# A change to a kernel

A Trainium2 kernel in raw Bass. Each change is traced through the code before it is run; then its result is given, and at the end why.

## The inputs

The reference program's inputs, by name, type and shape:

~~~text
x: float32 [8, 512, 256]
ctx_1024: float32 [8, 512, 256]
mask_Bx1xSxS2_ik1: int32 [8, 1, 512, 512]
L0_attn_ln_w: float32 [256]
L0_attn_ln_b: float32 [256]
L0_attn_in_proj_w: float32 [1288, 256]
L0_attn_conv_w: float32 [768, 4]
L0_attn_conv_b: float32 [768]
L0_attn_dt_bias: float32 [8]
L0_attn_A_log: float32 [8]
L0_attn_D: float32 [8]
L0_attn_norm_w: float32 [512]
L0_attn_out_proj_w: float32 [256, 512]
L0_xattn_adj: float32 [512, 512]
L0_xattn_Wq: float32 [256, 256]
L0_xattn_bq: float32 [256]
L0_xattn_Wk: float32 [256, 256]
L0_xattn_bk: float32 [256]
L0_xattn_Wv: float32 [256, 256]
L0_xattn_bv: float32 [256]
L0_xattn_Wo: float32 [256, 256]
L0_xattn_bo: float32 [256]
L0_ffn_tile_sigs: float32 [8, 32]
L0_ffn_W: float32 [8, 256, 256]
L0_ffn_b: float32 [8, 256]
~~~

## The kernel

This version passes the check below. Parts that the changes do not touch are left out, as marked.

~~~python
from contextlib import ExitStack
import numpy as np
import concourse.bass as bass
from concourse import mybir
F32 = mybir.dt.float32
F32R = mybir.dt.float32r
I32 = mybir.dt.int32
U32 = mybir.dt.uint32
ALU = mybir.AluOpType
ACT = mybir.ActivationFunctionType
AX = mybir.AxisListType
P = 128
B, S, E = 8, 512, 256
C = S // P
KE = E // P
DI, DS, NH, HD, DC = 512, 128, 8, 64, 4
KI = DI // P
CT = (DI + 2 * DS) // P
TAPS = DC - 1
AH, AD = 16, 16
HG = 4
G = AH // HG
VW = 17
VT = 32
UNITS = C * AH
GROUPS = C * G
HP = AH // 2
PRE = 3
RING = 4
LAG = 3
PV = HG + LAG
OUT = AH + LAG
EVAC_DVE = (1, 5, 7, 11, 15)
NT = 8
PD = 32
EPS = 1e-5
MASKED = -1e30
SEG = 32
SEGS = S // SEG + NT
BLOCKS = SEGS * SEG // P
PAIRS = BLOCKS * B // 2
ROW = B * E
LAST = B - 1
AHEAD = 4
PAIR = [(k, n) for k in range(AHEAD) for n in range(B // 2 - 1)] + [(k, B // 2 - 1) for k in range(AHEAD)] + [(k, n) for k in range(AHEAD, BLOCKS) for n in range(B // 2)]
ROWS = [[(k, j) for j in range(B - 1)] for k in range(AHEAD)] + [[(k, B - 1) for k in range(AHEAD)]] + [[(k, j) for j in range(B)] for k in range(AHEAD, BLOCKS)]
SUMMED = [max(i for i, (kk, n) in enumerate(PAIR) if kk == k) + 1 for k in range(BLOCKS)]
STATS_IN = 4
PLACED_IN = 2
PLACE_AT = (0, 4, 14, 16)
STATS_AT = [(g, (2 * n, 2 * n + 1)) for g in range(STATS_IN, AHEAD) for n in range(B // 2)] + [(None, None)] * 10 + [(AHEAD, range(AHEAD))] + [
    (g, (2 * n, 2 * n + 1)) for g in range(AHEAD + 1, BLOCKS + 1) for n in range(B // 2)]
def rows_of(i):
    k, n = PAIR[i]
    return k + 1 if k >= AHEAD else AHEAD if n == B // 2 - 1 else k
RT = dict(slot=P, first=NT, seg_at=S // SEG, seg=SEGS, before=NT * NT, block_at=BLOCKS - 1, blk=BLOCKS, blk_slot=BLOCKS, pos1=C)
CONV_ORDER = (4, 5, 0, 1, 2, 3)
ROUTE_B = B - 2
ONCE = {"cwb": 0, "prep": 0, "rload": ROUTE_B, "r0": ROUTE_B, "r1": ROUTE_B, "r2": ROUTE_B, "r3": ROUTE_B, **{k: LAST for k in ("fw", "fb", "fg", "fs", "fr", "fl")}}
def conv_split(b):
    return ((4, 3), (5, 0, 1, 2)) if b == 0 else ((4, 0, 2, 3), (5, 1))
TICKS = 20
STAGES = {
# ... lines 64 to 102 left out
FIRST = {
# ... lines 104 to 142 left out
    ("q1", 3): {"pe": 405, "act": 382}, ("q2", 3): {"pe": 540, "act": 517}, ("qsplit", 3): {"dve": 835, "sp": 667}, ("qin", 3): {"sp": 915},
    ("cwb",): {"dve": -1913}, ("prep",): {"dve": -1887}, ("rload",): {"sp": 775}, ("r0",): {"act": -2570},
    ("r1",): {"pe": -2260, "dve": -1430}, ("r2",): {"pe": 1685, "dve": -45}, ("r3",): {"pe": 200, "dve": -1425},
}
STAGES.update({("fw",): {"sp": 690}, ("fb",): {"pool": 600}})
STAGES.update({("fg", k): {"pool": tick} for k, tick in enumerate((800, 830, 810, 820))})
STAGES.update({("fs", k, n): {"dve": 960 + 80 * k + 20 * n} for k in range(STATS_IN) for n in range(B // 2)})
STAGES.update({("fr", k): {"pool": 1025 + 80 * k} for k in range(STATS_IN)})
STAGES.update({("fl", k, j): {"act": (1000, 1120)[k] + 20 * j} for k in range(PLACED_IN) for j in range(P // SEG)})
FINAL = {
    ("xq", 2): {"dve": 290, "pool": 940}, ("q1", 2): {"pe": 300, "act": 300}, ("q2", 2): {"pe": 330, "act": 330}, ("qsplit", 2): {"dve": 360, "sp": 365},
    ("qin", 2): {"sp": 370}, ("xq", 3): {"dve": 430, "pool": 1120}, ("q1", 3): {"pe": 440, "act": 440}, ("q2", 3): {"pe": 480, "act": 480},
    ("qsplit", 3): {"dve": 520, "sp": 525}, ("qin", 3): {"sp": 530},
# ... lines 156 to 158 left out
LEAD = 96
SLOTS = LEAD + B * UNITS + 16
F_AT = SLOTS - 13
F_PACE = 3
def pairs_at(s_, ahead):
    i, r = divmod(s_ - F_AT + ahead, F_PACE)
    return [i] * (r == 0 and 0 <= i < PAIRS)
def pairs_left(ahead):
    return range((SLOTS - 1 - F_AT + ahead) // F_PACE + 1, PAIRS)
# ... lines 168 to 186 left out
WHEN = schedule()
M_BANKS = 2
S_BANKS = 3
M_TILES = {}
# ... lines 191 to 200 left out
def build(nc, t):
    ctx = ExitStack()
    with ctx:
        def sb(name, shape, dt=F32):
            return ctx.enter_context(nc.sbuf_tensor(name, shape, dt))
        def sem(name):
            return ctx.enter_context(nc.semaphore(name))
        q_d = nc.dram_tensor("q_d", (B, C, 2, E, P), F32, kind="Internal").ap()
        k_d = nc.dram_tensor("k_d", (B, 2, E, S), F32, kind="Internal").ap()
        x2_early = nc.dram_tensor("x2_early", (S, LAST * E), F32, kind="Internal").ap()
        x2_late = nc.dram_tensor("x2_late", (S, E), F32, kind="Internal").ap()
        ident = sb("ident", [P, P])
        triu = sb("triu", [P, P])
        stril = sb("stril", [P, P], F32R)
        ones = sb("ones", [P, P])
        nhalf = sb("nhalf", [P, 8])
        proj = sb("proj", [P, KE * CT * P + KE * DI + PRE * (DC - 1 + S)])
# ... lines 218 to 233 left out
        st, mv, ve, rs = sb("st", [P, C, 6]), sb("mv", [P, C, 2]), sb("ve", [P, C, 2]), sb("rs", [P, C, 2])
        xnr = sb("xnr", [P, 2, C, E])
        xn, xr = xnr[:, 0, :, :], xnr[:, 1, :, :]
        x1, xq = sb("x1", [P, C, E]), xr
# ... lines 238 to 246 left out
        L = sb("L", [P, NH, P])
# ... lines 248 to 253 left out
        ti, yg = sb("ti", [P, NH, HD]), sb("yg", [P, NH, HD])
        ygT = sb("ygT", [P, KI, P])
        tap = ygT
        state = sb("state", [P, NH, HD])
        sdec = state
        ss, se, rr = sb("ss", [P, 1]), sb("se", [P, 1]), sb("rr", [P, 1])
        st2, mv2, ve2, r2 = sb("st2", [P, 6]), sb("mv2", [P, 2]), sb("ve2", [P, 1]), sb("r2", [P, 1])
        kf = zt
        kp = sb("kp", [P, 2, KE, S], F32R)
        xqT, qf = sb("xqT", [P, KE, P]), sb("qf", [P, KE, P])
        qp = sb("qp", [P, 2, KE, P], F32R)
        vas = [sb(f"va_{i}", [P, C, AH, VW]) for i in range(2)]
        ams = [sb(f"am_{i}", [P, C, S]) for i in range(2)]
        q_st = sb("q_st", [P, 2, AH, P], F32R)
        k_st = sb("k_st", [P, HP, S], F32R)
        T = sb("T", [P, RING, S])
        nmx = sb("nmx", [P, RING])
        PT = sb("PT", [P, 2, HG, C, P])
# ... lines 272 to 275 left out
        row_of, expert_of = sb("row_of", [P, BLOCKS], I32), sb("expert_of", [P, BLOCKS], I32)
# ... lines 277 to 280 left out
        x_f = [kp[:, :, :, :].rearrange("p o k s -> p (o k s)").bitcast(F32), xnr[:, :, :, :].rearrange("p o c e -> p (o c e)"),
               xc[:, :, :].rearrange("p c s -> p (c s)")[:, 0:ROW], xio[:, :, :].rearrange("p i n -> p (i n)"),
               flat[:, 0:ROW], flat[:, ROW:2 * ROW]]
# ... lines 284 to 288 left out
        st_f, mv_f = small[:, :, 0:6 * B], small[:, :, 6 * B:8 * B]
        ve_f, r_f = small[:, :, 8 * B:9 * B], small[:, :, 9 * B:10 * B]
        pm = [ctx.enter_context(nc.psum_tensor(f"pm{i}", [P, 512], F32)) for i in range(M_BANKS)]
        ps = [ctx.enter_context(nc.psum_tensor(f"ps{i}", [P, 512], F32)) for i in range(S_BANKS)]
        pt = [ctx.enter_context(nc.psum_tensor(f"pt{i}", [P, 512], F32)) for i in range(2)]
        po = ctx.enter_context(nc.psum_tensor("po", [P, 512], F32))
# ... lines 295 to 298 left out
        PER = dict(
            pre_copied=CT,
            x_loaded=16, ctx_loaded=16, mask_loaded0=16, mask_loaded1=16, stats=C, mean_var=C, var_eps=2, rstd=1, normed=C, ln_x=C, residual=1,
            conv_pool=0, tap_product=0, conv_dve=0, tanh=CT, silu=CT, z_tanh=C, dt_step=12, dt_exp=1, dt_series=2, dt_ready=4, gram_masked=C, decay_mask=2 * C, L=2 * C,
            weights=C, x_dt=C, x_decayed=C - 1, x_D=C, y_inter=C - 1, y_gated=C, sumsq=C, meansq=C, gate_rstd=C, state_decayed=C - 2,
            stats2=C, mean_var2=C, var_eps2=C, rstd2=C, query_normed=C, x1_bias=C, k_high=2, k_low=2, q_biased=C, q_high=C, q_low=C,
            v_half=2, mask_bias=C, score_bias=16, k_out=16 * 4, q_out=16 * 4 * C,
            k_in0=16 * 8, k_in1=16 * 8, k_in2=16 * 8, k_in3=16 * 8, q_in0=16 * 16, q_in1=16 * 16, score=UNITS, row_max=UNITS, probs=UNITS, turned=UNITS, evac_act=C * (AH - len(EVAC_DVE)), evac_dve=C * len(EVAC_DVE),
            pv=GROUPS, sums_out=C, sums_turned=C, recip=C, heads_normed=C,
            x2_out0=16 * 2, x2_out1=16 * 2)
        sems = {n: sem(n) for n in PER}
        def at(name, b, k):
            return max(b * PER[name] + k, 0)
        def tile(name, b):
            return M_TILES.get((name, b), 0)
        def bank(name, b):
            return pm[tile(name, b) % M_BANKS]
        def full(name, b):
            return m_full[tile(name, b) % M_BANKS]
        def read(name, b):
            return m_read[tile(name, b) % M_BANKS]
        def latest(names, b):
            return max((n for n in names if (n, b) in M_TILES), key=lambda n: M_TILES[n, b], default=names[0])
        def full_at(name, b):
            return tile(name, b) // M_BANKS + 1 if b >= 0 else 0
        def read_at(name, b):
            return full_at(name, b)
        def free_at(name, b):
            return tile(name, b) // M_BANKS
        step = {n: sem(n) for n in (
            "f_signs", "f_routed", "f_onehot", "f_tables", "f_rows", "f_w", "f_placed", "f_b",
            "f_stats", "f_mean_var", "f_var_eps", "f_rstd", "f_normed", "f_turned", "f_copied", "f_product", "f_sum", "f_biased", "f_x2_late", "f_out")}
        f_in = [sem(f"f_in{k}") for k in range(BLOCKS)]
        f_in_late = [sem(f"f_in_late{k}") for k in range(BLOCKS)]
        route_loads = sem("route_loads")
        rcol, _n = {}, 0
        for _k, _w in RT.items():
            rcol[_k] = rt[:, _n:_n + _w]
            _n += _w
        tmp = kp[:, :, :, :].rearrange("p o k s -> p (o k s)").bitcast(F32)
        pos_e, sig_e = tmp[0:PD, 0:S], tmp[0:PD, S:S + NT]
        LEFT, RIGHT, OH, ST = 0, 800, 960, 1000
        def column(ap, n):
            return ap[:, :], t[n].rearrange("(k p) -> p k", p=P)
        def matrix(ap, n):
            return ap[:, :, :], t[n].rearrange("(k p) n -> p k n", p=P)
        def row(ap, n):
            return ap, t[n].partition_broadcast(P)
        sp_loads = [((ident[:, :], t["ident"]), ident_in), (matrix(wxbc, "wxbc"), w_in),
# ... lines 348 to 354 left out
        def total(which):
            return 16 * sum(1 for _, s_ in sp_loads + act_loads + kv_loads + more_loads if s_ is which)
        def unit(u):
            return u // AH, u % AH
        def evac_by(u):
            return "evac_dve" if u % AH in EVAC_DVE else "evac_act"
        def evac_at(u):
            return u // AH * (len(EVAC_DVE) if u % AH in EVAC_DVE else AH - len(EVAC_DVE)) + sum(1 for w in range(u % AH + 1) if (w in EVAC_DVE) == (u % AH in EVAC_DVE))
        def mt_order(mt):
            return CONV_ORDER.index(mt)
        def conv_by(mt, b):
            return "conv_pool" if mt in conv_split(b)[0] else "conv_dve"
        def conv_nth(mt, b):
            e = mt not in conv_split(b)[0]
            return sum(len(conv_split(i)[e]) for i in range(b)) + conv_split(b)[e].index(mt)
        def taps_at(mt, b, taps):
            return TAPS * conv_nth(mt, b) + taps if b >= 0 else 0
        with nc.allow_non_contiguous_dma("vectors of weights, once"), nc.Block() as block:
            @block.sync
            def _(sp):
                def load_x(b):
                    sp.dma_start(x_in[:, :, :], t["x"][b * S:(b + 1) * S, :].rearrange("(c p) e -> p c e", p=P)).then_inc(sems["x_loaded"], 16)
                def load_ctx(b):
                    sp.dma_start(ctx_in[:, :, :], t["ctxT"][b * E:(b + 1) * E, :].rearrange("(k p) s -> p k s", p=P)).then_inc(sems["ctx_loaded"], 16)
                def load_mask(b):
                    sp.dma_start(ams[b % 2][:, :, :].bitcast(I32), t["mask"][b * S:(b + 1) * S, :].rearrange("(c p) s -> p c s", p=P)).then_inc(sems[f"mask_loaded{b % 2}"], 16)
                def k_in(b, g):
                    for r, hl in enumerate((0, 1, 0, 1)):
                        src = k_d[b, hl, g * HG * AD:(g + 1) * HG * AD, :].rearrange("(n h d) s -> h d n s", h=2, d=AD)
                        for h in range(2):
                            sp.dma_start(k_st[(4 * h + r) * AD:(4 * h + r + 1) * AD, HG // 2 * g:HG // 2 * (g + 1), :].bitcast(F32),
                                         src[h]).then_inc(sems[f"k_in{g}"], 16)
                def q_in(b, c):
                    for r, hl in enumerate((0, 0, 1, 1)):
                        src = q_d[b, c, hl].rearrange("(n h d) s -> h d n s", h=2, d=AD)
                        for h in range(2):
                            sp.dma_start(q_st[(4 * h + r) * AD:(4 * h + r + 1) * AD, c % 2, :, :].rearrange("p (n h) i -> p h n i", h=2)[:, h, :, :].bitcast(F32), src[h]).then_inc(sems[f"q_in{c % 2}"], 16)
# ... lines 392 to 399 left out
                def m(stg, b):
# ... lines 401 to 439 left out
                        q_in(b, c)
                    if k == "op":
                        q = stg[1]
                        sp.wait_ge(read(stg, b), read_at(stg, b))
                        if b < LAST:
                            sp.dma_start(x2_early[q * P:(q + 1) * P, b * E:(b + 1) * E], x1[:, q, :]).then_inc(sems[f"x2_out{q % 2}"], 16)
                        else:
                            sp.dma_start(x2_late[q * P:(q + 1) * P, :], x1[:, q, :]).then_inc(step["f_x2_late"], 16)
                    if k == "fw":
                        last = latest([("bc", i) for i in range(CT)] + [("z", c) for c in range(C)], b)
                        sp.wait_ge(full(last, b), full_at(last, b))
                        sp.wait_ge(sems["conv_dve"], TAPS * sum(len(conv_split(i)[1]) for i in range(B)))
                        sp.wait_ge(sems["conv_pool"], TAPS * sum(len(conv_split(i)[0]) for i in range(B)))
                        sp.dma_start(w_f, t["w_f"].rearrange("(k p) t e -> p k t e", p=P)).then_inc(step["f_w"], 16)
                for s_ in range(SLOTS):
# ... lines 455 to 458 left out
            def _(pe):
                def mm(out, lhsT, rhs, first, last):
                    return pe.matmul(out, lhsT, rhs, start=first, stop=last)
                def m(stg, b):
# ... lines 463 to 571 left out
                    if k == "o":
                        c = stg[1]
                        pe.wait_ge(read(("yT", c), b), free_at(("yT", c), b))
                        pe.wait_ge(sems["y_gated"], at("y_gated", b, c + 1))
                        for kt in range(KI):
                            ins = pe.transpose(bank(("yT", c), b)[:, kt * P:(kt + 1) * P], yg[:, :, :].rearrange("p h d -> p (h d)")[:, kt * P:(kt + 1) * P], ident[:, :])
# ... lines 578 to 636 left out
                def score(a, u):
                    qt, h = unit(u)
                    if h == 0:
                        pe.wait_ge(sems[f"q_in{qt % 2}"], at(f"q_in{qt % 2}", a, 16 * 8 * (qt // 2 + 1)))
                    if qt == 0 and h % HG == 0:
                        pe.wait_ge(sems[f"k_in{h // HG}"], at(f"k_in{h // HG}", a, 16 * 8))
                    pe.wait_ge(sems["row_max"], at("row_max", a, u + 1 - S_BANKS))
                    if a == 0 and u == 0:
                        pe.wait_ge(setup["zeros"], 4)
                    mm(ps[(a * UNITS + u) % S_BANKS][:, :], q_st[:, qt % 2, h, :], k_st[:, h // 2, :], True, True).then_inc(sems["score"], 1)
                def turn(a, u):
                    pe.wait_ge(sems["probs"], at("probs", a, u + 1))
                    pe.wait_ge(sems[evac_by(u - 2)], at(evac_by(u - 2), a, evac_at(u - 2)))
                    for kt in range(C):
                        ins = pe.transpose(pt[u % 2][:, kt * P:(kt + 1) * P], T[:, u % RING, kt * P:(kt + 1) * P], ident[:, :])
                    ins.then_inc(sems["turned"], 1)
# ... lines 653 to 670 left out
                def turn_out(a, qt):
                    pe.wait_ge(sems["sums_out"], at("sums_out", a, qt + 1))
                    for g in range(G):
                        ins = pe.transpose(po[:, g * P:(g + 1) * P], OTs[:, g * P:(g + 1) * P], ident[:, :])
                    ins.then_inc(sems["sums_turned"], 1)
                def pair(i):
                    pe.wait_ge(step["f_normed"], 2 * (i + 1))
                    pe.wait_ge(step["f_copied"], max(0, i - 1))
                    if i < 2:
                        pe.wait_ge(sems[evac_by(UNITS - 2 + i)], at(evac_by(UNITS - 2 + i), LAST, evac_at(UNITS - 2 + i)))
                    for q in range(2 * KE):
                        ins = pe.transpose(pt[i % 2][:, q * P:(q + 1) * P], n_f[:, i % 2, q * P:(q + 1) * P], ident[:, :])
                    ins.then_inc(step["f_turned"], 1)
                    if i:
                        product(i - 1)
                def product(i):
                    pe.wait_ge(step["f_placed"], P // SEG * (PAIR[i][0] + 1))
                    pe.wait_ge(step["f_copied"], i + 1)
                    pe.wait_ge(step["f_sum"], max(0, i - 1))
                    if i < 2:
                        pe.wait_ge(sems["row_max"], at("row_max", B, 0))
# ... lines 692 to 722 left out
            def _(act):
# ... lines 724 to 806 left out
                        act.wait_ge(sems["y_gated"], at("y_gated", b, c + 1))
# ... lines 808 to 841 left out
                def silu(b, mt):
                    act.wait_ge(sems[conv_by(mt, b)], taps_at(mt, b, TAPS))
                    act.wait_ge(sems["silu"], at("silu", b, mt_order(mt) - 1))
                    act.activation(th[:, mt_order(mt) % 2, :], xc[:, mt, :], ACT.Tanh).then_inc(sems["tanh"], 1)
                def evac(a, v):
                    n = v // HG
                    act.wait_ge(sems["turned"], at("turned", a, v + 1))
                    act.wait_ge(sems["pv"], at("pv", a, n - 1))
                    act.copy(PT[:, n % 2, v % HG, :, :].rearrange("p k i -> p (k i)"), pt[v % 2][:, :]).then_inc(sems["evac_act"], 1)
                def take_sums(a, qt):
                    act.wait_ge(sems["pv"], at("pv", a, G * (qt + 1)))
                    act.wait_ge(sems["sums_turned"], at("sums_turned", a, qt))
                    act.copy(OTs[:, :], po[:, :]).then_inc(sems["sums_out"], 1)
                def place(k, j):
# ... lines 856 to 859 left out
                    if j == 0 and k == 1:
                        act.wait_ge(sems["sumsq"], at("sumsq", B, 0))
                        act.wait_ge(sems["y_gated"], at("y_gated", B, 0))
                        act.wait_ge(sems["silu"], at("silu", B, 0))
                    if j == 0 and k == 2:
# ... lines 865 to 867 left out
                    if j == 0 and k >= AHEAD:
                        act.wait_ge(step["f_product"], SUMMED[k - AHEAD])
                    expert = act.value_load(seg_expert[0:1, P // SEG * k + j:P // SEG * k + j + 1], min_val=0, max_val=NT - 1)
                    act.copy(seg_w[k % AHEAD][:, j, :, :], w_f[:, :, bass.ds(expert, 1), :].rearrange("p k o e -> p k (o e)")).then_inc(step["f_placed"], 1)
                def copy_pair(i):
                    act.wait_ge(step["f_turned"], i + 1)
                    act.wait_ge(step["f_product"], max(0, i - 1))
                    act.copy(t_f[:, i % 2, :], pt[i % 2][:, :]).then_inc(step["f_copied"], 1)
                    for k in range(PLACED_IN, BLOCKS):
                        for j in range(P // SEG):
                            if i == PLACE_AT[k - PLACED_IN] + j // (1 + (k == AHEAD)):
                                place(k, j)
                def exp(a, u):
                    act.wait_ge(sems["row_max"], at("row_max", a, u + 1))
                    act.activation(T[:, u % RING, :], T[:, u % RING, :], ACT.Exp, bias=nmx[:, u % RING:u % RING + 1], scale=-1.0).then_inc(sems["probs"], 1)
# ... lines 883 to 899 left out
            def route(dve, stg, b):
                def then(ins):
                    ins.then_inc(step["f_routed"], 1)
                    routed[0] += 1
                    dve.wait_ge(step["f_routed"], routed[0])
                def view(at_, *shape):
                    n = int(np.prod(shape))
                    ap = tmp[:, at_:at_ + n]
                    return ap.rearrange("p (a b) -> p a b", b=shape[-1]) if len(shape) == 2 else ap
                def over(ap, shape, axis):
                    letters = {1: "p (o a) -> p o a", 2: "p (a o) -> p a o"}[axis]
                    return ap.rearrange(letters, o=1).broadcast_to(shape)
# ... lines 912 to 932 left out
                    then(dve.tensor_tensor(before, over(segs, [P, NT, NT], 1), rcol["before"].rearrange("p (a b) -> p a b", b=NT), ALU.mult))
# ... lines 934 to 959 left out
                if stg[0] == "r3":
# ... lines 961 to 963 left out
                    dve.wait_ge(read(stg, b), read_at(stg, b))
                    dve.tensor_copy(row_of[:, :], held).then_inc(step["f_rows"], 1)
            @block.vector
            def _(dve):
# ... lines 968 to 975 left out
                def m(stg, b):
                    k = stg[0]
                    if k == "cwb":
                        dve.wait_ge(consts, total(consts))
                        dve.tensor_scalar(cw[:, :, :], cw[:, :, :], 0.5, None, ALU.mult).then_inc(setup["dve"], 1)
                        dve.tensor_scalar(cb[:, :], cb[:, :], 0.5, None, ALU.mult).then_inc(setup["dve"], 1)
                    if k == "prep":
                        dve.wait_ge(more_consts, total(more_consts))
                        dve.tensor_scalar(bq[:, :], bq[:, :], AD ** -0.5, None, ALU.mult).then_inc(setup["scaled"], 1)
                        dve.tensor_copy(stril[:, :], sq[:, 0:P]).then_inc(setup["scaled"], 1)
                        for kt in range(KI):
# ... lines 987 to 998 left out
                    if k == "ln1":
                        dve.wait_ge(sems["x_loaded"], at("x_loaded", b, 16))
                        for c in range(C):
                            dve.bn_stats(st[:, c, :], x_in[:, c, :]).then_inc(sems["stats"], 1)
                        dve.wait_ge(sems["ln_x"], at("ln_x", b, 0))
                        for c in range(C):
                            dve.wait_ge(sems["stats"], at("stats", b, c + 1))
                            dve.bn_aggr(mv[:, c, :], st[:, c, :]).then_inc(sems["mean_var"], 1)
                        dve.wait_ge(sems["mean_var"], at("mean_var", b, C))
                        dve.tensor_scalar(ve[:, :, 0:1], mv[:, :, 1:2], EPS, None, ALU.add).then_inc(sems["var_eps"], 1)
                        dve.tensor_scalar(ve[:, :, 1:2], mv[:, :, 1:2], 1.0 + EPS, EPS * EPS, ALU.mult, ALU.add).then_inc(sems["var_eps"], 1)
                    if k == "ln2":
                        dve.wait_ge(sems["rstd"], at("rstd", b, 1))
# ... lines 1012 to 1026 left out
                        def step(ins):
                            ins.then_inc(sems["dt_step"], 1)
# ... lines 1029 to 1032 left out
                    if stg == ("dt2", 0):
                        dve.wait_ge(sems["dt_exp"], at("dt_exp", b, 1))
                        dve.tensor_scalar(r, e, 2.0, None, ALU.add).then_inc(sems["dt_step"], 1)
                        dve.wait_ge(sems["dt_step"], at("dt_step", b, 3))
                        dve.reciprocal(y, r).then_inc(sems["dt_step"], 1)
                        dve.wait_ge(sems["dt_step"], at("dt_step", b, 4))
                        dve.tensor_tensor(y, y, e, ALU.mult).then_inc(sems["dt_step"], 1)
                    if stg == ("dt2", 1):
                        dve.wait_ge(sems["dt_step"], at("dt_step", b, 5))
                        dve.tensor_tensor(y2, y, y, ALU.mult).then_inc(sems["dt_step"], 1)
                        dve.wait_ge(sems["dt_step"], at("dt_step", b, 6))
                        dve.tensor_scalar(acc, y2, 1.0 / 15, None, ALU.mult).then_inc(sems["dt_step"], 1)
                    if stg in (("dt2", 1), ("dt2", 2)):
                        for i, d in ((0, 13), (1, 11)) if stg[1] == 1 else ((2, 9), (3, 7), (4, 5)):
# ... lines 1047 to 1064 left out
                    if k == "z":
                        c = stg[1]
                        dve.wait_ge(sems["y_gated"], at("y_gated", b, c))
                        dve.wait_ge(sems["z_tanh"], at("z_tanh", b, c + 1))
                        dve.scalar_tensor_tensor(zs[:, :], zt[:, c % 2, :], 1.0, bank(stg, b)[:, :], ALU.add, ALU.mult).then_inc(read(stg, b), 1)
# ... lines 1070 to 1106 left out
                    if k == "inter":
                        if c:
                            dve.wait_ge(sems["y_gated"], at("y_gated", b, c))
                            dve.wait_ge(sems["x_D"], at("x_D", b, c + 1))
                            dve.wait_ge(full(("inter", c), b), full_at(("inter", c), b))
# ... lines 1112 to 1115 left out
                    if k == "intra":
                        if c:
                            dve.wait_ge(sems["y_inter"], at("y_inter", b, c))
                        else:
                            dve.wait_ge(sems["y_gated"], at("y_gated", b, 0))
                            dve.wait_ge(sems["x_D"], at("x_D", b, 1))
                        dve.wait_ge(full(("intra", c), b), full_at(("intra", c), b))
# ... lines 1123 to 1133 left out
                    if k == "gate":
# ... lines 1135 to 1141 left out
                        dve.wait_ge(read(("z", c), b), read_at(("z", c), b))
                        dve.tensor_tensor(yg[:, :, :], ti[:, :, :], zs[:, :].rearrange("p (h d) -> p h d", d=HD), ALU.mult).then_inc(sems["y_gated"], 1)
                    if k == "gate2":
                        c = stg[1]
                        dve.wait_ge(sems["gate_rstd"], at("gate_rstd", b, c))
                        dve.wait_ge(sems["sumsq"], at("sumsq", b, c + 1))
                        dve.tensor_scalar(se[:, :], ss[:, :], 0.25 / DI, EPS, ALU.mult, ALU.add).then_inc(sems["meansq"], 1)
                    if k == "x1":
                        c = stg[1]
# ... lines 1151 to 1155 left out
                        dve.wait_ge(sems[f"x2_out{c % 2}"], at(f"x2_out{c % 2}", b - 1, 16 * (c // 2 + 1)))
                        dve.scalar_tensor_tensor(x1[:, c, :], bank(("out", c), b)[:, 0:E], rr[:, 0:1], xr[:, c, :], ALU.mult, ALU.add).then_inc(read(("out", c), b), 1)
                        dve.wait_ge(read(("out", c), b), read_at(("out", c), b))
                        dve.bn_stats(st2[:, :], x1[:, c, :]).then_inc(sems["stats2"], 1)
                        dve.wait_ge(sems["stats2"], at("stats2", b, c + 1))
                        dve.bn_aggr(mv2[:, :], st2[:, :]).then_inc(sems["mean_var2"], 1)
                        dve.wait_ge(sems["mean_var2"], at("mean_var2", b, c + 1))
                        dve.tensor_scalar(ve2[:, :], mv2[:, 1:2], EPS, None, ALU.add).then_inc(sems["var_eps2"], 1)
                    if k == "xq":
                        c = stg[1]
                        dve.wait_ge(sems["rstd2"], at("rstd2", b, c + 1))
                        dve.tensor_scalar(xq[:, c, :], x1[:, c, :], mv2[:, 0:1], r2[:, 0:1], ALU.subtract, ALU.mult).then_inc(sems["query_normed"], 1)
                    if k == "silu":
                        silu(b, stg[1])
# ... lines 1170 to 1182 left out
                        dve.wait_ge(sems["q_biased"], at("q_biased", b, c + 1))
                        dve.wait_ge(read(("q", c), b), read_at(("q", c), b))
                        dve.tensor_copy(qp[:, 0, :, :], qf[:, :, :]).then_inc(sems["q_high"], 1)
                        dve.wait_ge(sems["q_high"], at("q_high", b, c + 1))
                        dve.tensor_tensor(qp[:, 1, :, :], qf[:, :, :], qp[:, 0, :, :].bitcast(F32), ALU.subtract).then_inc(sems["q_low"], 1)
                    if k == "fs":
                        stats(stg[1], (2 * stg[2], 2 * stg[2] + 1))
                    if k == "op":
                        q = stg[1]
                        dve.wait_ge(full(stg, b), full_at(stg, b))
                        dve.wait_ge(sems["x1_bias"], at("x1_bias", b, q + 1))
                        dve.tensor_tensor(x1[:, q, :], bank(stg, b)[:, 0:E], x1[:, q, :], ALU.add).then_inc(read(stg, b), 1)
                def stats(g, rows):
                    done = sum(len(ROWS[i]) for i in range(g))
                    for o, (k, j) in enumerate(ROWS[g]):
                        if o in rows:
                            if g != AHEAD and j == 0:
                                dve.wait_ge(f_in[k], 16)
                            if j == B - 1:
                                dve.wait_ge(f_in_late[k], 16)
                            dve.bn_stats(st_f[:, k, 6 * j:6 * (j + 1)], x_f[k][:, j * E:(j + 1) * E]).then_inc(step["f_stats"], 1)
                    for o, (k, j) in enumerate(ROWS[g]):
                        if o in rows:
                            dve.wait_ge(step["f_stats"], done + o + 1)
                            dve.bn_aggr(mv_f[:, k, 2 * j:2 * j + 2], st_f[:, k, 6 * j:6 * (j + 1)]).then_inc(step["f_mean_var"], 1)
                    if len(ROWS[g]) - 1 in rows:
                        dve.wait_ge(step["f_mean_var"], done + len(ROWS[g]))
                        var = mv_f[:, :, :].rearrange("p b (j o) -> p b j o", o=2)[:, :, :, 1:2]
                        ve = ve_f[:, :, :].rearrange("p b (j o) -> p b j o", o=1)
                        if g == AHEAD:
                            dve.tensor_scalar(ve[:, 0:AHEAD, B - 1, :], var[:, 0:AHEAD, B - 1, :], EPS, None, ALU.add).then_inc(step["f_var_eps"], 1)
                        else:
                            k, w = ROWS[g][0][0], len(ROWS[g])
                            dve.tensor_scalar(ve[:, k, 0:w, :], var[:, k, 0:w, :], EPS, None, ALU.add).then_inc(step["f_var_eps"], 1)
                def normalise(i):
                    k, n = PAIR[i]
                    dve.wait_ge(step["f_rstd"], rows_of(i) + 1)
                    dve.wait_ge(step["f_turned"], max(0, i - 1))
                    for j in (2 * n, 2 * n + 1):
                        dve.tensor_scalar(n_f[:, i % 2, j % 2 * E:(j % 2 + 1) * E], x_f[k][:, j * E:(j + 1) * E], mv_f[:, k, 2 * j:2 * j + 1], r_f[:, k, j:j + 1],
                                          ALU.subtract, ALU.mult).then_inc(step["f_normed"], 1)
                    g, part = (STATS_AT[i] if i < len(STATS_AT) else (None, None))
                    if g is not None:
                        stats(g, part)
                    if i >= 2:
                        add_product(i - 2)
                def add_product(i):
                    k, n = PAIR[i]
                    dve.wait_ge(step["f_biased"], i + 1)
                    dve.wait_ge(step["f_product"], i + 1)
                    two = x_f[k][:, 2 * n * E:2 * (n + 1) * E]
                    dve.tensor_tensor(two, ps[i % 2][:, :], two, ALU.add).then_inc(step["f_sum"], 1)
                def conv(b, mt):
                    src = pre[:, mt_order(mt) % PRE, :]
                    dve.wait_ge(read(("bc", mt), b), read_at(("bc", mt), b))
                    dve.wait_ge(sems["pre_copied"], at("pre_copied", b, mt_order(mt) + 1))
                    for j in range(DC - 1):
                        dve.wait_ge(sems["conv_dve"], taps_at(mt, b, j))
                        dve.scalar_tensor_tensor(xc[:, mt, :], src[:, j:j + S], cw[:, mt, j:j + 1], xc[:, mt, :], ALU.mult, ALU.add).then_inc(sems["conv_dve"], 1)
                def silu(b, mt):
                    i = mt_order(mt)
                    dve.wait_ge(sems["tanh"], at("tanh", b, i + 1))
                    dve.scalar_tensor_tensor(xc[:, mt, :], th[:, i % 2, :], 1.0, xc[:, mt, :], ALU.add, ALU.mult).then_inc(sems["silu"], 1)
                def take_max(a, u):
                    qt, h = unit(u)
                    if u == 0:
                        dve.wait_ge(sems["score_bias"], at("score_bias", a, 16))
                    dve.wait_ge(sems["turned"], at("turned", a, u + 1 - RING))
                    dve.wait_ge(sems["score"], at("score", a, u + 1))
                    dve.tensor_tensor_reduce(T[:, u % RING, :], ps[(a * UNITS + u) % S_BANKS][:, :], ams[a % 2][:, qt, :], -1.0, 3e38, ALU.add, ALU.min, nmx[:, u % RING:u % RING + 1]).then_inc(sems["row_max"], 1)
                def evac(a, v):
                    n = v // HG
                    dve.wait_ge(sems["turned"], at("turned", a, v + 1))
                    dve.wait_ge(sems["pv"], at("pv", a, n - 1))
                    dve.tensor_copy(PT[:, n % 2, v % HG, :, :].rearrange("p k i -> p (k i)"), pt[v % 2][:, :]).then_inc(sems["evac_dve"], 1)
                def norm_heads(a, qt):
                    dve.wait_ge(sems["sums_turned"], at("sums_turned", a, qt + 1))
                    if qt >= 2:
                        dve.wait_ge(full(("ot", qt - 2), a), full_at(("ot", qt - 2), a))
                    else:
                        dve.wait_ge(full(("ot", qt + 2), a - 1), full_at(("ot", qt + 2), a - 1))
                    po3 = po[:, :].rearrange("p (h v) -> p h v", h=AH)
                    dve.reciprocal(rden[:, :], po3[:, :, AD]).then_inc(sems["recip"], 1)
                    dve.wait_ge(sems["recip"], at("recip", a, qt + 1))
                    dve.tensor_tensor(On[:, qt % 2, :, :], po3[:, :, 0:AD], rden[:, :].rearrange("p (h o) -> p h o", o=1).broadcast_to([P, AH, AD]),
                                      ALU.mult).then_inc(sems["heads_normed"], 1)
# ... lines 1269 to 1287 left out
            def _(pool):
# ... lines 1289 to 1306 left out
                def m(stg, b):
# ... lines 1308 to 1310 left out
                    if k == "ln1":
                        pool.wait_ge(sems["var_eps"], at("var_eps", b, 2))
                        pool.tensor_tensor(rs[:, :, :].rearrange("p c k -> p (c k)"), ve[:, :, :].rearrange("p c k -> p (c k)"), nhalf[:, 0:2 * C], ALU.pow).then_inc(sems["rstd"], 1)
                    if k == "ln2r":
                        pool.wait_ge(sems["ln_x"], at("ln_x", b, C))
# ... lines 1316 to 1329 left out
                    if k == "gx":
                        c = stg[1]
                        pool.wait_ge(read(("xt", c), b), read_at(("xt", c), b))
                        if c:
                            pool.wait_ge(full(("intra", c - 1), b), full_at(("intra", c - 1), b))
                            pool.wait_ge(sems["y_gated"], at("y_gated", b, c))
                        else:
                            pool.wait_ge(full(("intra", C - 1), b - 1), full_at(("intra", C - 1), b - 1))
# ... lines 1338 to 1370 left out
                    if k == "fg":
                        k = stg[1]
                        if k == 0:
                            pool.wait_ge(step["f_rows"], 1)
                            for i in range(2):
                                pool.wait_ge(sems[f"x2_out{i}"], at(f"x2_out{i}", LAST, 0))
                            pool.wait_ge(sems["k_out"], at("k_out", b + 1, 0))
                        if k == 1:
                            pool.wait_ge(full(("xqT", C - 1), b), full_at(("xqT", C - 1), b))
                        if k == 2:
                            last = latest([("gb", C - 1), ("xt", C - 1), ("inter", C - 1)], b)
                            pool.wait_ge(full(last, b), full_at(last, b))
                        if k == 3:
                            last = latest([("k", 0), ("k", 1), ("v", 0), ("v", 1)], b)
# ... lines 1385 to 1388 left out
                    if k == "fb":
                        pool.wait_ge(read(("intra", C - 1), b), read_at(("intra", C - 1), b))
                        pool.wait_ge(full(("state", C - 2), b), full_at(("state", C - 2), b))
                        for i in range(BLOCKS):
                            pool.indirect_dma_start(b_f[:, i, :], None, t["b_f"], bass.IndirectOffsetOnAxis(expert_of[:, i:i + 1].bitcast(U32), 0),
                                                    bounds_check=NT - 1, oob_is_err=False).then_inc(step["f_b"], 16)
                    if k == "fr":
                        rstd(stg[1])
                    if k == "xq":
                        c = stg[1]
                        pool.wait_ge(sems["query_normed"], at("query_normed", b, c + 1))
                        pool.tensor_tensor(x1[:, c, :], x1[:, c, :], bob[:, :], ALU.add).then_inc(sems["x1_bias"], 1)
                def early(k):
                    pool.indirect_dma_start(x_f[k][:, 0:LAST * E], None, x2_early, bass.IndirectOffsetOnAxis(row_of[:, k:k + 1].bitcast(U32), 0),
                                            bounds_check=S - 1, oob_is_err=False).then_inc(f_in[k], 16)
                def rstd(g):
                    pool.wait_ge(step["f_var_eps"], g + 1)
                    if g == AHEAD:
                        pool.tensor_tensor(r_f[:, 0:AHEAD, B - 1:B], ve_f[:, 0:AHEAD, B - 1:B], nhalf[:, 0:AHEAD].rearrange("p (k o) -> p k o", o=1), ALU.pow).then_inc(step["f_rstd"], 1)
                    else:
                        k, w = ROWS[g][0][0], len(ROWS[g])
                        pool.tensor_tensor(r_f[:, k, 0:w], ve_f[:, k, 0:w], nhalf[:, 0:w], ALU.pow).then_inc(step["f_rstd"], 1)
                for s_ in range(SLOTS):
                    for stg, b in WHEN["pool"][s_]:
                        m(stg, b)
                def late(k):
                    pool.indirect_dma_start(x_f[k][:, LAST * E:ROW], None, x2_late, bass.IndirectOffsetOnAxis(row_of[:, k:k + 1].bitcast(U32), 0),
                                            bounds_check=S - 1, oob_is_err=False).then_inc(f_in_late[k], 16)
                def bias(i):
                    k, n = PAIR[i]
                    pool.wait_ge(step["f_normed"], 2 * (i + 1))
                    rows = x_f[k][:, 2 * n * E:2 * (n + 1) * E].rearrange("p (b e) -> p b e", e=E)
                    pool.tensor_tensor(rows, rows, b_f[:, k, :].rearrange("p (o e) -> p o e", o=1).broadcast_to([P, 2, E]), ALU.add).then_inc(step["f_biased"], 1)
                def scatter(k):
                    pool.wait_ge(step["f_sum"], SUMMED[k])
                    pool.indirect_dma_start(t["out"], bass.IndirectOffsetOnAxis(row_of[:, k:k + 1].bitcast(U32), 0), x_f[k], None,
                                            bounds_check=S - 1, oob_is_err=False).then_inc(step["f_out"], 16)
                pool.wait_ge(step["f_b"], 16 * BLOCKS)
                for i in range(PAIRS):
# ... lines 1428 to 1443 left out
def _positions():
    div = np.exp(np.arange(0, PD, 2, dtype=np.float32) * np.float32(-np.log(10000.0) / PD))
    ang = np.arange(S, dtype=np.float32)[:, None] * div
    pe = np.zeros((S, PD), np.float32)
    pe[:, 0::2], pe[:, 1::2] = np.sin(ang), np.cos(ang)
    return pe
def _route_table():
    p, t_ = np.arange(P), np.arange(NT)
    rows = dict(slot=np.arange(P), first=NT - t_, seg_at=SEG * np.arange(S // SEG), seg=np.arange(SEGS), before=(t_[None, :] < t_[:, None]).reshape(-1),
                block_at=P * np.arange(1, BLOCKS), blk=np.arange(BLOCKS), blk_slot=(P * np.arange(BLOCKS)[None, :] + p[:, None]) // SEG,
                pos1=P * np.arange(C)[None, :] + p[:, None] + 1)
    return np.concatenate([np.broadcast_to(rows[k], (P, w)) for k, w in RT.items()], 1).astype(np.float32)
def _arrays(x, ctx_1024, mask_Bx1xSxS2_ik1, **w):
    def lay(a):
        return np.ascontiguousarray(np.asarray(a))
# ... lines 1459 to 1474 left out
def kernel(**inputs):
    import concourse.bacc as bacc
    from concourse.bass_utils import run_bass_kernel_spmd
    nc = bacc.Bacc("TRN2", target_bir_lowering=False, num_devices=1)
    arrays = {f"in_{k}": v for k, v in _arrays(**inputs).items()}
    t = {k[3:]: nc.dram_tensor(k, v.shape, mybir.dt.from_np(v.dtype), kind="ExternalInput").ap() for k, v in arrays.items()}
    t["out"] = nc.dram_tensor("out", (S, ROW), F32, kind="ExternalOutput").ap()
    build(nc, t)
    r = run_bass_kernel_spmd(nc, [arrays], core_ids=[0])
    return np.ascontiguousarray(r.results[0]["out"].reshape(S, B, E).transpose(1, 0, 2))
~~~

## The check

Each version is built for the chip and then run in the instruction-level simulator with its race detector on. The run must end, and the outputs must be finite and agree with the reference within bounds. A version can fail by a data race, a semaphore race, a deadlock, NaN or inf, wrong values, a read of memory that it has not written, or a refusal by the build. The simulator fills memory that was never written with NaN and refuses most reads of bytes that still belong to an earlier tile.

## Change 1, to the kernel above

~~~diff
--- before.py
+++ after.py
@@ -146,7 +146,7 @@
 }
 STAGES.update({("fw",): {"sp": 690}, ("fb",): {"pool": 600}})
 STAGES.update({("fg", k): {"pool": tick} for k, tick in enumerate((800, 830, 810, 820))})
-STAGES.update({("fs", k, n): {"dve": 960 + 80 * k + 20 * n} for k in range(STATS_IN) for n in range(B // 2)})
+STAGES.update({("fs", k): {"dve": 1020 + 80 * k} for k in range(STATS_IN)})
 STAGES.update({("fr", k): {"pool": 1025 + 80 * k} for k in range(STATS_IN)})
 STAGES.update({("fl", k, j): {"act": (1000, 1120)[k] + 20 * j} for k in range(PLACED_IN) for j in range(P // SEG)})
 FINAL = {
@@ -208,6 +208,7 @@
         q_d = nc.dram_tensor("q_d", (B, C, 2, E, P), F32, kind="Internal").ap()
         k_d = nc.dram_tensor("k_d", (B, 2, E, S), F32, kind="Internal").ap()
         x2_early = nc.dram_tensor("x2_early", (S, LAST * E), F32, kind="Internal").ap()
+        mv_d = nc.dram_tensor("mv_d", (S, 2 * LAST), F32, kind="Internal").ap()
         x2_late = nc.dram_tensor("x2_late", (S, E), F32, kind="Internal").ap()
         ident = sb("ident", [P, P])
         triu = sb("triu", [P, P])
@@ -258,6 +259,7 @@
         sdec = state
         ss, se, rr = sb("ss", [P, 1]), sb("se", [P, 1]), sb("rr", [P, 1])
         st2, mv2, ve2, r2 = sb("st2", [P, 6]), sb("mv2", [P, 2]), sb("ve2", [P, 1]), sb("r2", [P, 1])
+        st3, mv3 = sb("st3", [P, 6]), sb("mv3", [P, C, 2])
         kf = zt
         kp = sb("kp", [P, 2, KE, S], F32R)
         xqT, qf = sb("xqT", [P, KE, P]), sb("qf", [P, KE, P])
@@ -305,7 +307,7 @@
             v_half=2, mask_bias=C, score_bias=16, k_out=16 * 4, q_out=16 * 4 * C,
             k_in0=16 * 8, k_in1=16 * 8, k_in2=16 * 8, k_in3=16 * 8, q_in0=16 * 16, q_in1=16 * 16, score=UNITS, row_max=UNITS, probs=UNITS, turned=UNITS, evac_act=C * (AH - len(EVAC_DVE)), evac_dve=C * len(EVAC_DVE),
             pv=GROUPS, sums_out=C, sums_turned=C, recip=C, heads_normed=C,
-            x2_out0=16 * 2, x2_out1=16 * 2)
+            x2_out0=16 * 2, x2_out1=16 * 2, stats3=C, mean_var3=C, mv_out=16)
         sems = {n: sem(n) for n in PER}
         def at(name, b, k):
             return max(b * PER[name] + k, 0)
@@ -329,6 +331,7 @@
             "f_signs", "f_routed", "f_onehot", "f_tables", "f_rows", "f_w", "f_placed", "f_b",
             "f_stats", "f_mean_var", "f_var_eps", "f_rstd", "f_normed", "f_turned", "f_copied", "f_product", "f_sum", "f_biased", "f_x2_late", "f_out")}
         f_in = [sem(f"f_in{k}") for k in range(BLOCKS)]
+        f_mv = [sem(f"f_mv{k}") for k in range(BLOCKS)]
         f_in_late = [sem(f"f_in_late{k}") for k in range(BLOCKS)]
         route_loads = sem("route_loads")
         rcol, _n = {}, 0
@@ -443,6 +446,9 @@
                         sp.wait_ge(read(stg, b), read_at(stg, b))
                         if b < LAST:
                             sp.dma_start(x2_early[q * P:(q + 1) * P, b * E:(b + 1) * E], x1[:, q, :]).then_inc(sems[f"x2_out{q % 2}"], 16)
+                            if q == C - 1:
+                                sp.wait_ge(sems["mean_var3"], at("mean_var3", b, C))
+                                sp.dma_start(mv_d.rearrange("(c p) n -> p c n", p=P)[:, :, 2 * b:2 * b + 2], mv3[:, :, :]).then_inc(sems["mv_out"], 16)
                         else:
                             sp.dma_start(x2_late[q * P:(q + 1) * P, :], x1[:, q, :]).then_inc(step["f_x2_late"], 16)
                     if k == "fw":
@@ -1186,34 +1192,40 @@
                         dve.wait_ge(sems["q_high"], at("q_high", b, c + 1))
                         dve.tensor_tensor(qp[:, 1, :, :], qf[:, :, :], qp[:, 0, :, :].bitcast(F32), ALU.subtract).then_inc(sems["q_low"], 1)
                     if k == "fs":
-                        stats(stg[1], (2 * stg[2], 2 * stg[2] + 1))
+                        stats(stg[1], range(B))
                     if k == "op":
                         q = stg[1]
                         dve.wait_ge(full(stg, b), full_at(stg, b))
                         dve.wait_ge(sems["x1_bias"], at("x1_bias", b, q + 1))
                         dve.tensor_tensor(x1[:, q, :], bank(stg, b)[:, 0:E], x1[:, q, :], ALU.add).then_inc(read(stg, b), 1)
+                        if b < LAST:
+                            dve.wait_ge(read(stg, b), read_at(stg, b))
+                            dve.bn_stats(st3[:, :], x1[:, q, :]).then_inc(sems["stats3"], 1)
+                            if q == 0:
+                                dve.wait_ge(sems["mv_out"], at("mv_out", b, 0))
+                            dve.wait_ge(sems["stats3"], at("stats3", b, q + 1))
+                            dve.bn_aggr(mv3[:, q, :], st3[:, :]).then_inc(sems["mean_var3"], 1)
                 def stats(g, rows):
-                    done = sum(len(ROWS[i]) for i in range(g))
-                    for o, (k, j) in enumerate(ROWS[g]):
-                        if o in rows:
-                            if g != AHEAD and j == 0:
-                                dve.wait_ge(f_in[k], 16)
-                            if j == B - 1:
-                                dve.wait_ge(f_in_late[k], 16)
-                            dve.bn_stats(st_f[:, k, 6 * j:6 * (j + 1)], x_f[k][:, j * E:(j + 1) * E]).then_inc(step["f_stats"], 1)
-                    for o, (k, j) in enumerate(ROWS[g]):
-                        if o in rows:
+                    if len(ROWS[g]) - 1 in rows:
+                        late = [k for k, j in ROWS[g] if j == B - 1]
+                        done = sum(1 for i in range(g) for _, j in ROWS[i] if j == B - 1)
+                        for k in late:
+                            dve.wait_ge(f_in_late[k], 16)
+                            dve.bn_stats(st_f[:, k, 6 * (B - 1):6 * B], x_f[k][:, LAST * E:ROW]).then_inc(step["f_stats"], 1)
+                        for o, k in enumerate(late):
                             dve.wait_ge(step["f_stats"], done + o + 1)
-                            dve.bn_aggr(mv_f[:, k, 2 * j:2 * j + 2], st_f[:, k, 6 * j:6 * (j + 1)]).then_inc(step["f_mean_var"], 1)
-                    if len(ROWS[g]) - 1 in rows:
-                        dve.wait_ge(step["f_mean_var"], done + len(ROWS[g]))
+                            dve.bn_aggr(mv_f[:, k, 2 * (B - 1):2 * B], st_f[:, k, 6 * (B - 1):6 * B]).then_inc(step["f_mean_var"], 1)
+                        dve.wait_ge(step["f_mean_var"], done + len(late))
+                        if g != AHEAD:
+                            dve.wait_ge(f_in[ROWS[g][0][0]], 16)
+                            dve.wait_ge(f_mv[ROWS[g][0][0]], 16)
                         var = mv_f[:, :, :].rearrange("p b (j o) -> p b j o", o=2)[:, :, :, 1:2]
                         ve = ve_f[:, :, :].rearrange("p b (j o) -> p b j o", o=1)
                         if g == AHEAD:
                             dve.tensor_scalar(ve[:, 0:AHEAD, B - 1, :], var[:, 0:AHEAD, B - 1, :], EPS, None, ALU.add).then_inc(step["f_var_eps"], 1)
                         else:
                             k, w = ROWS[g][0][0], len(ROWS[g])
-                            dve.tensor_scalar(ve[:, k, 0:w, :], var[:, k, 0:w, :], EPS, None, ALU.add).then_inc(step["f_var_eps"], 1)
+                            dve.tensor_scalar(ve[:, k, 0:w, :], var[:, k, 0:w, :], 0.0, EPS, ALU.max, ALU.add).then_inc(step["f_var_eps"], 1)
                 def normalise(i):
                     k, n = PAIR[i]
                     dve.wait_ge(step["f_rstd"], rows_of(i) + 1)
@@ -1375,6 +1387,8 @@
                             for i in range(2):
                                 pool.wait_ge(sems[f"x2_out{i}"], at(f"x2_out{i}", LAST, 0))
                             pool.wait_ge(sems["k_out"], at("k_out", b + 1, 0))
+                            pool.wait_ge(sems["y_gated"], at("y_gated", b + 1, 0))
+                            pool.wait_ge(sems["mv_out"], at("mv_out", LAST, 0))
                         if k == 1:
                             pool.wait_ge(full(("xqT", C - 1), b), full_at(("xqT", C - 1), b))
                         if k == 2:
@@ -1401,6 +1415,8 @@
                 def early(k):
                     pool.indirect_dma_start(x_f[k][:, 0:LAST * E], None, x2_early, bass.IndirectOffsetOnAxis(row_of[:, k:k + 1].bitcast(U32), 0),
                                             bounds_check=S - 1, oob_is_err=False).then_inc(f_in[k], 16)
+                    pool.indirect_dma_start(mv_f[:, k, 0:2 * LAST], None, mv_d, bass.IndirectOffsetOnAxis(row_of[:, k:k + 1].bitcast(U32), 0),
+                                            bounds_check=S - 1, oob_is_err=False).then_inc(f_mv[k], 16)
                 def rstd(g):
                     pool.wait_ge(step["f_var_eps"], g + 1)
                     if g == AHEAD:
~~~

### Trace

1. Hunks in order.
- `STAGES`: four `("fs", k, n)` entries per k become one `("fs", k)` at dve tick 1020+80k.
- New DRAM `mv_d` (512, 14).
- New SBUF `st3` [P,6] and `mv3` [P,4,2].
- `PER` gains `stats3=4`, `mean_var3=4`, `mv_out=16`. There are six new semaphores `f_mv{k}`.
- SP `op`, q=3, b<7: a wait on `mean_var3`, then a DMA of `mv3` to `mv_d` columns 2b:2b+2.
- DVE `fs` passes `range(B)`. `op` gains `bn_stats` and `bn_aggr` for b<7.
- `stats()` computes only column 7 and waits for `f_in` and `f_mv`. `ve` gains a max with 0.
- Pool `fg` 0 gains waits on `y_gated` and `mv_out`.
- `early(k)` gains a gather into `mv_f[:, k, 0:14]`.

2. Stage keys. With B=8 the old last key was `("fs", k, 3)` at 960+80k+60 = 1020+80k, the same tick as the new one. `("fr", k)` follows on Pool at 1025+80k. The handler reads only `stg[1]`, so a two-element key is enough, and `ONCE` matches the name `fs`. `schedule` is left out; no printed line needs the third element.

3. DVE `op`, b=0, q=0. The `tensor_tensor` writes `x1[:, 0, :]` and increments `read(stg, b)`. The new `wait_ge(read(stg, b), read_at(stg, b))` precedes `bn_stats(st3, x1)`, so the RAW is closed by a semaphore, as the Trainium skill's Vector page demands. `stats3` reaches 1, the wait is `at(0,1)`=1, and `bn_aggr` follows. At b=6, q=3 the wait is 6·4+4=28, the last of 28 increments.

4. Can `bn_stats` of q=1 overwrite `st3` while `bn_aggr` of q=0 reads it? Between them stands the wait on `read(op, 1)`, whose increment comes from a DVE `tensor_tensor` queued after that `bn_aggr`. The Trainium skill calls the DVE strict FIFO, and that wait needs a later DVE instruction to finish. Overlap is excluded.

5. Can `mv3` be overwritten under the SP DMA? At b=1, q=0 DVE waits `mv_out >= 16`; at b=6 it waits 96. Exactly b DMAs can have been issued then, because DMA b waits for `mean_var3` 4b+4, which comes after this DVE wait. No two DMAs of this semaphore are in flight together, so partial engine increments cannot satisfy the wait early.

6. Is there a cycle? SP waits for `mean_var3` of batch b, which DVE produces directly after the op that SP already awaited. DVE next waits for `mv_out` only at `op` 0 of b+1, and the DMA itself waits on nothing further. No cycle arises here. At b=7 both additions are skipped.

7. Is the next write of `x1` ordered behind the added read? The DVE has waited for `stats3` before `bn_aggr`, and `x1` of the next batch is written by the DVE in stage `x1`. The Pool bias write follows `query_normed`, later still. This is ordered.

8. Layout. `mv_d.rearrange("(c p) n -> p c n")[:, :, 2b:2b+2]` is [128,4,2], as is `mv3`. Element (p,c) goes to row 128c+p, the same row that `x2_early[q*P:(q+1)*P]` gives chunk q. The gather takes 14 floats by the same `row_of` into `mv_f[:, k, 0:14]`; row j reads 2j and 2j+1. The largest b is 6, columns 12:14, within 14. Internal DRAM, SBUF and the Pool indirect queue are legal operands.

9. Reading `mv_d`. `fg` 0 has b=7 and waits `at("mv_out", 7, 0)`=112=7·16. All seven DMAs have landed, and `fg` ticks 810, 820 and 830 come later on the same Pool queue. Can 112 be reached? The older wait on `x2_out` at 7·32 already needs all ops of batch 6, so nothing later on Pool is required.

10. Could the `y_gated` wait of 32 in `fg` 0 deadlock? It needs the four gates of batch 7. `FINAL` puts dve `xq` 3 at 430, and that stage follows `x1` 3, which uses gate 3's output. So the gates and their Pool predecessors precede Pool tick 800. The Pool `xq` stages at 940 and 1120 follow, but only feed `op`, not a gate. There is no cycle in the printed stages.

11. `stats` counts. g=0..3: rows have length 7, 6 is in `range(8)`, `late` is empty, `done`=0, the wait on `f_mean_var` is 0, then `f_in[k]` and `f_mv[k]` at 16. g=4: `late`=[0,1,2,3], waits 1..4, then 4. g=5: the call with part (6,7) contains 7; `done`=4, `late`=[4], waits 5. g=6: `done`=5, waits 6. Parts (0,1),(2,3),(4,5) do nothing. `f_var_eps` still rises once per g, which matches `rstd`'s g+1.

12. Waits removed with the old block. The old `f_in[k]` wait also protected `normalise`'s read of `x_f[k]`. It is kept before `f_var_eps`, then `f_rstd`, then `normalise`. `mv_f` means read there are covered by `f_mv[k]` in the same chain. Row 7 keeps `f_in_late`.

13. Padding slots. 6·128=768 slots hold 512 rows; indices above 511 are skipped (`oob_is_err=False`), so their `mv_f` entries keep old bytes. Formerly `bn_stats` wrote every partition. Can a stale variance make `pow(-0.5)` NaN? `ALU.max` with 0.0 before EPS gives at least 1e-5, so at most about 316 as rstd. A stale finite mean gives a finite row, transposed by identity and never scattered. This needs old bytes that were written and finite. The allocation of `small` is left out; the added `y_gated` wait points to storage reused from the gated-scan buffers, written in every batch. If it were fresh memory, this would be a NaN.

14. Reused storage of `small`. The first write moves from DVE at about tick 960 to a Pool DMA at 800, so the waits on the DVE queue no longer protect it. The new `y_gated` wait at 32 does. Does an ACT or PE access of that storage come after the last gate? With `ti` as owner, the last printed DVE reader is `gate`, whose completion is `y_gated`. The line that names the owner, and ACT's square after `act.wait_ge(sems["y_gated"]...)`, are left out; no printed line contradicts the guard.

15. Later accesses in `small`: `ve_f`, `r_f` and column 14:16 of `mv_f` are disjoint from 0:14, so `early(4)` and `early(5)` do not meet the DVE writes of other columns. Nine extra semaphores and 56 bytes per partition are small growth.

16. Weighing: every printed count, order and layout closes. The riskiest access is the early gather into `mv_f`, closed by `pool.wait_ge(sems["y_gated"], at("y_gated", b + 1, 0))`, with stale padding closed by the max. What remains is the unseen owner of `small`, where a race or NaN is possible. The forecast is a pass.

Verdict before the run: it passes the check (chance of passing: 80 in 100).

### Result

The version passed the check. It also gave the right result on a Trainium2 chip.

## Why change 1 passed

A near version produced NaN or inf:

~~~text
NonfiniteError: ti has 2 nan elements, 1.5625%
~~~

From that version to this one:

~~~diff
--- before.py
+++ after.py
@@ -1226,5 +1226,5 @@
                         else:
                             k, w = ROWS[g][0][0], len(ROWS[g])
-                            dve.tensor_scalar(ve[:, k, 0:w, :], var[:, k, 0:w, :], EPS, None, ALU.add).then_inc(step["f_var_eps"], 1)
+                            dve.tensor_scalar(ve[:, k, 0:w, :], var[:, k, 0:w, :], 0.0, EPS, ALU.max, ALU.add).then_inc(step["f_var_eps"], 1)
                 def normalise(i):
                     k, n = PAIR[i]
~~~

The easiest place to break is the padding. Six blocks of 128 slots hold 512 rows, and `early(k)` gathers with `bounds_check=S - 1, oob_is_err=False`, so a padding slot keeps the old bytes of `mv_f`. Before the change, `bn_stats` and `bn_aggr` wrote means and variances in every partition; now columns 0 to 13 come only from the gather. A stale negative "variance" plus `EPS` goes to Pool's `pow` with `nhalf`; a negative base there gives NaN.

The line that prevents it is `0.0, EPS, ALU.max, ALU.add`: a stale finite value gives at least 1e-5, so `r_f` stays finite.

The near version differs only in lacking that max, and its run stopped with `ti has 2 nan elements, 1.5625%`. That is 2 of 128 elements, which fits a one-column operand such as `r_f[:, k, j:j + 1]`, likely read in `normalise`; the message does not name the instruction. It does name `ti`, so the statistics lie in the gated scan's buffer. That buffer is free for the Pool gather after `pool.wait_ge(sems["y_gated"], at("y_gated", b + 1, 0))`. The rule is from the code and the message: the gather skips rows, so what it leaves must be made harmless.

The trace in hindsight. Step 13 decided it: it found the skipped slots, the stale variance and the max that closes them. Recounted: 768 slots, 28 `mean_var3` increments, 112 for `mv_out`, nine semaphores and 56 bytes all hold. Steps 13 and 14 rested on the left-out allocation of `small`, with `ti` as a guess; the near version's message confirms `ti`. Step 2 left `schedule` open and step 10 reasoned only over printed stages; the passing run settles for the simulator that the build accepts the keys and that no deadlock occurs. The detector's silence settles the race doubt of step 14 for that run. The chip gave the right result as well, which by itself proves no ordering.

To carry over. When a computation over all partitions is replaced by an indirect gather that skips out-of-range rows, check what the skipped partitions still hold and whether a later function such as `pow` with a negative exponent stays finite on it.
